# A change to a kernel

A Trainium2 kernel in raw Bass. Each change is traced through the code before it is run; then its result is given, and at the end why.

## The inputs

From the reference program:

~~~python
kernel_name = 'mk_decoder_preln_d1_seqx_r8_6a9439'
~~~

The reference program's inputs, by name, type and shape:

~~~text
x: float32 [4, 256, 128]
ctx_1024: float32 [4, 64, 128]
L0_attn_w_qkv: float32 [128, 384]
L0_attn_ln_w: float32 [128]
L0_attn_w_proj: float32 [128, 128]
L0_xattn_ln_gamma: float32 [128]
L0_xattn_ln_beta: float32 [128]
L0_xattn_w_q: float32 [128, 1024]
L0_xattn_w_kv: float32 [128, 2048]
L0_xattn_w_out: float32 [1024, 128]
L0_xattn_b_out: float32 [128]
L0_xattn_gate: float32 [1]
L0_ffn_router_w: float32 [16, 128]
L0_ffn_bias: float32 [16]
L0_ffn_gate_w: float32 [16, 128, 128]
L0_ffn_up_w: float32 [16, 128, 128]
L0_ffn_down_w: float32 [16, 128, 128]
L0_ffn_sh_gate_w: float32 [128, 256]
L0_ffn_sh_up_w: float32 [128, 256]
L0_ffn_sh_down_w: float32 [256, 128]
~~~

## The kernel

This version passes the check below. Parts that the changes do not touch are left out, as marked.

~~~python
from contextlib import ExitStack
import concourse.bass as bass
from concourse import mybir
F32 = mybir.dt.float32
F32R = mybir.dt.float32r
ALU = mybir.AluOpType
ACT = mybir.ActivationFunctionType
AX = mybir.AxisListType
P = 128
QUAD = 32
def decoder_layer(
    nc: bass.Bass,
# ... lines 13 to 33 left out
):
    B, T, D = x_in.shape
    NT = B * T // P
    TPB = T // P
    LS = 32
    HD = 8
    H1 = D // HD
    NR = 4
    NG = P // LS
    HR = H1 // NR
    VA = HR * (HD + 1)
    CTX = ctx_in.shape[1]
    INNER = w_q.shape[1]
    DH = 64
    H2 = INNER // DH
    NPAIR = H2 // 2
    E, _, F = gate_w.shape
    NSH = sh_gate_w.shape[1] // F
    NE = E + NSH
    NGRP = 4
    EPG = E // NGRP
    TOPK = 4
    CHUNK = 512
# ... lines 57 to 62 stand in the diff
    assert D == P and F == P and CTX == 64 and HR == 4 and NR * QUAD == P and LS == QUAD
    with ExitStack() as ctx:
        def sb(name, shape, dt=F32):
            return ctx.enter_context(nc.sbuf_tensor(name, shape, dt))
        def sem(name):
            return ctx.enter_context(nc.semaphore(name))
        wide = ctx.enter_context(nc.psum_tensor("banks", [P, 8, 512], F32))
        bank = [wide[:, i, :] for i in range(8)]
        wqkv_sb = sb("wqkv_sb", [P, 3 * D])
        wproj_sb = sb("wproj_sb", [P, D])
        wq_sb = sb("wq_sb", [P, INNER])
        wkv_sb = sb("wkv_sb", [P, 2 * INNER])
        wout_sb = sb("wout_sb", [P, NPAIR, D])
# ... lines 76 to 78 left out
        row = sb("row", [CTX, D])
        biasrow = sb("biasrow", [CTX, D])
        rowb = sb("rowb", [P, E + 1])
        rw_sb = sb("rw_sb", [E, D])
        rwT = sb("rwT", [P, E])
        ctx_sb = sb("ctx_sb", [P, 2, D])
# ... lines 85 to 91 stand in the diff
        hmask = sb("hmask", [P, HR])
        half = sb("half", [P, 2])
        tgate = sb("tgate", [P, 1])
        x = sb("x", [P, NT, D])
        stats1 = sb("stats1", [P, NT, 6])
        stats = sb("stats", [P, 3, 2, 6])
        mv = sb("mv", [P, 3, NT, 2])
# ... lines 99 to 114 stand in the diff
        s1 = sb("s1", [P, 2, NR, HR * LS])
        mx1 = sb("mx1", [P, 2, H1])
# ... lines 117 to 121 left out
        ctxT = sb("ctxT", [P, B, CTX])
        wqT = sb("wqT", [P, NPAIR, D])
# ... lines 124 to 136 stand in the diff
        eneg = sb("eneg", [P, NT, E])
        score = sb("score", [P, NT, E])
        biased = sb("biased", [P, NT, E])
        r_a = sb("r_a", [P, NT, E])
        r_b = sb("r_b", [P, NT, E])
        r_c = sb("r_c", [P, NT, E])
# ... lines 143 to 147 left out
        wsum = sb("wsum", [P, NT])
        combine = sb("combine", [P, NT, E])
# ... lines 150 to 156 stand in the diff
        small_l = sem("small_loaded")
        rowb_l = sem("rowb_loaded")
# ... lines 159 to 165 left out
        gu_l = [sem(f"gu_loaded{i}") for i in range(RING)]
        dn_l = sem("dn_loaded")
        stored = sem("stored")
# ... lines 169 to 219 left out
        sub2_s = sem("sub2")
# ... lines 221 to 225 left out
        p2Tc_s = sem("p2T_copied")
        o2_s = sem("out2")
        res2_s = sem("residual2")
        wsplit_hi = sem("w_hi")
        wsplit_lo = sem("w_lo")
        x3T_s = sem("x3T_copied")
        x3hi_s = sem("x3hi")
        x3lo_s = sem("x3lo")
        lg_s = sem("logits")
        eneg_s = sem("exp_logits")
        route = sem("route_step")
        comb_s = sem("combine_ready")
        h_s = sem("h_done")
# ... lines 239 to 244 stand in the diff
        XB = [bank[n] for n in (2, 3, 4, 5)]
        PV, P1T = bank[4], bank[5]
        FOLD = 6
# ... lines 248 to 261 stand in the diff
            1: ([("A", 0)], [("kv", 4)]),
            2: ([("kv", 5)], [("A", 1)]),
# ... lines 264 to 274 left out
        STEPS = 2 * NT + 3
# ... lines 276 to 285 left out
        def copies_before(u, banks=None):
# ... lines 287 to 292 left out
        def _(sp):
            xt = x_in.rearrange("b (n p) d -> b p n d", p=P)
            def load_expert(e, slot):
                ed = bass.ds(e, 1)
                sp.dma_start(gu_w[:, slot, 0, :], gate_w[ed].rearrange("e d f -> (e d) f")).then_inc(gu_l[slot], 16)
                sp.dma_start(gu_w[:, slot, 1, :], up_w[ed].rearrange("e d f -> (e d) f")).then_inc(gu_l[slot], 16)
# ... lines 299 to 303 left out
            sp.dma_start(ctx_sb[:, :, :], ctx_in.rearrange("(n c) s d -> (c s) n d", c=2)).then_inc(ctx_l, 16)
            sp.dma_start(wq_sb[:, :], w_q).then_inc(wq_l, 16)
            sp.dma_start(wkv_sb[:, :], w_kv).then_inc(wkv_l, 16)
            sp.dma_start(rowb[:, E:E + 1], gate.partition_broadcast(P)).then_inc(rowb_l, 16)
            sp.dma_start(rowb[:, 0:E], router_bias.partition_broadcast(P)).then_inc(rowb_l, 16)
            sp.dma_start(row[:, :], b_out.partition_broadcast(CTX)).then_inc(row_l, 16)
            sp.dma_start(gamma_col[:, :], gamma.rearrange("(p o) -> p o", o=1)).then_inc(small_l, 16)
            sp.dma_start(beta_col[:, :], beta.rearrange("(p o) -> p o", o=1)).then_inc(small_l, 16)
            sp.dma_start(wproj_sb[:, :], w_proj).then_inc(wproj_l, 16)
            sp.dma_start(wout_sb[:, :, :], w_out.rearrange("(j p) d -> p j d", p=P)).then_inc(wout_l, 16)
            sp.dma_start(rw_sb[:, :], router_w).then_inc(rw_l, 16)
            for n in range(NSH):
                sp.dma_start(gu_w[:, n, 0, :], sh_gate_w[:, n * F:(n + 1) * F]).then_inc(gu_l[n], 16)
                sp.dma_start(gu_w[:, n, 1, :], sh_up_w[:, n * F:(n + 1) * F]).then_inc(gu_l[n], 16)
# ... lines 318 to 334 stand in the diff
            engine.wait_ge(rs2_s, t + 1)
            engine.tensor_tensor(p2[:, t % 4, :, :], p2[:, t % 4, :, :],
                                 rs2[:, t % 2, :].unsqueeze(2).to_broadcast([P, H2, CTX]), ALU.mult).then_inc(pn2_s, 1)
        @block.gpsimd
        def _(pool):
            def norm_scale(n, t, scale, eps):
                pool.wait_ge(mv_s[n], t + 1)
                pool.tensor_scalar(ve[:, n, t, :], mv[:, n, t, 1:2], scale, eps, ALU.mult, ALU.add).then_inc(ve_s[n], 1)
                pool.tensor_scalar(nmean[:, n, t, :], mv[:, n, t, 0:1], -1.0, 0.0,
                                   ALU.mult, ALU.add).then_inc(nm_s[n], 1)
# ... lines 345 to 387 left out
            def value_ones():
                pool.wait_ge(vbd_zero, 2)
                pool.wait_ge(rqk_s, 3)
                for h in range(HR):
                    pool.memset(vbd[QUAD * h:QUAD * (h + 1), :, :, :, h, HD:HD + 1], 1.0).then_inc(vbd_one, 1)
# ... lines 393 to 395 left out
            def bias_times_gate():
                pool.wait_ge(row_l, 16)
                pool.wait_ge(tg_r, 1)
                pool.tensor_scalar(biasrow[:, :], row[:, :], tgate[0:CTX, :], 0.0, ALU.mult, ALU.add).then_inc(bias_g, 1)
            def add_bias():
                pool.wait_ge(bias_g, 1)
# ... lines 402 to 407 stand in the diff
                                   zero_col[:, :].unsqueeze(2).to_broadcast([P, 2, F]), ALU.add).then_inc(wsplit_hi, 1)
                pool.wait_ge(wsplit_hi, n + 1)
                pool.tensor_tensor(gu_lo[:, slot, :, :], gu_w[:, slot, :, :], gu_hi[:, slot, :, :].bitcast(F32),
                                   ALU.subtract).then_inc(wsplit_lo, 1)
# ... lines 412 to 422 left out
            for i in range(STEPS):
                if 2 <= i < NT + 2:
                    norm_scale(1, i - 2, 1.0 + LN_EPS, LN_EPS * LN_EPS)
# ... lines 426 to 431 stand in the diff
                    add_bias()
                if i == NT:
                    norm_p2(pool, 0)
                if NT + 3 <= i < 2 * NT + 3:
                    norm_scale(2, i - NT - 3, 1.0, LN_EPS)
# ... lines 437 to 450 stand in the diff
                sc.wait_ge(xT_s[0], p + 1)
                sc.copy(xnT[:, p, :], XA[p][:, 0:2 * P]).then_inc(xnT_s, 1)
            def square(p):
# ... lines 454 to 456 left out
                sc.activation(sq[:, p % 2, :, :, :].rearrange("p a n d -> p (a n d)"), XB[p], ACT.Square).then_inc(sq_s, 1)
            def copy_q(p):
                sc.copy(q_raw[:, p, :, :], XB[p].rearrange("p (a n d) -> p a n d", a=2, n=2)[:, :, 0, :]).then_inc(q_s, 1)
            def copy_qT(p):
                sc.wait_ge(qTp_s, p + 1)
                sc.copy(qT[:, p, :], XA[p][:, 0:2 * P]).then_inc(qT_s, 1)
            def copy_v(p):
# ... lines 464 to 466 left out
                for h in range(HR):
                    hs = slice(QUAD * h, QUAD * (h + 1))
                    last = sc.copy(vbd[hs, 2 * p:2 * p + 2, :, :, h, 0:HD].rearrange("p t g r d -> p (t g r) d"),
# ... lines 470 to 490 left out
            def copy_fold(u, part=None):
                kind, j = u
# ... lines 493 to 497 left out
                elif kind == "wq":
                    sc.activation(wqT[:, :, :].rearrange("p j d -> p (j d)"),
                                  wide[:, 4:6, :].rearrange("p n s -> p (n s)"), ACT.Copy,
                                  scale=float(DH) ** -0.5).then_inc(f_copied, 1)
                elif kind == "kv":
                    sc.copy(kv_sb[:, j, :, :].rearrange("p m s -> p (m s)"),
                            bank[min(fold_banks(u))]).then_inc(f_copied, 1)
                elif kind == "A":
                    for n in range(2):
                        if n == part or part is None:
                            sc.copy(qk_fold[:, :, 4 * j + 2 * n:4 * j + 2 * n + 2, :].rearrange("p b n s -> p n b s"),
                                    bank[FOLD + n].rearrange("p (n b s) -> p n b s", n=2, b=B)
                                    ).then_inc(f_copied if n else half_s, 1)
                elif kind == "x2":
                    if j == 0:
                        sc.wait_ge(small_l, 32)
                    sc.activation(xn2T[:, j, :], T1[:, XN2COL:XN2COL + 2 * P], ACT.Identity, scale=gamma_col[:, :],
                                  bias=beta_col[:, :]).then_inc(f_copied, 1)
                elif kind == "rw":
                    sc.copy(rwT[:, :], T1[:, RWCOL:RWCOL + E]).then_inc(f_copied, 1)
# ... lines 518 to 523 stand in the diff
                                          scale=tgate[:, :]).then_inc(f_copied if n else half_s, 1)
            def exp2(t):
                p = p2[:, t % 4, :, :].rearrange("p h k -> p (h k)")
                sc.wait_ge(sub2_s, t + 1)
                sc.activation(p, p, ACT.Exp).then_inc(p2_s, 1)
            def copy_p2T(t):
                for n in range(2):
                    sc.wait_ge(p2T_s, 2 * t + n + 1)
# ... lines 532 to 542 stand in the diff
                    sc.wait_ge(x3lo_s, t - 1)
                    sc.wait_ge(lg_s, t - 1)
# ... lines 545 to 553 stand in the diff
            sc.copy(vbd[:, NT // 2:NT, :, :, :, :].rearrange("p t g r h d -> p (t g r h d)"),
                    zero_col[:, 0:1].to_broadcast([P, NT // 2 * NG * NR * VA])).then_inc(vbd_zero, 1)
# ... lines 556 to 602 left out
            for i in range(NT + 1, STEPS):
                for u in units_of(i, 0):
# ... lines 605 to 624 stand in the diff
                dve.wait_ge((res1_s, res2_s)[n - 1], t + 1)
                dve.bn_stats(stats[:, n, t % 2, :], x[:, t, :]).then_inc(bn_s[n], 1)
# ... lines 627 to 721 left out
            def residual2(t):
                dve.wait_ge(o2_s, t + 1)
                dve.wait_ge(xn_s[1], t + 1)
                dve.tensor_tensor(x[:, t, :], OUT2[:, 0:D], x[:, t, :], ALU.add).then_inc(res2_s, 1)
            def split_x3(t):
                dve.wait_ge(x3hi_s, t + 1)
                dve.tensor_tensor(x3lo[:, t * P:(t + 1) * P], x3T[:, t % 2, :],
                                  x3hi[:, t * P:(t + 1) * P].bitcast(F32), ALU.subtract).then_inc(x3lo_s, 1)
# ... lines 730 to 733 left out
                dve.wait_ge(route, step[0])
            def views(ts):
# ... lines 736 to 742 stand in the diff
                dve.wait_ge(rowb_l, 32)
                then(dve.tensor_scalar(r_a[:, ts, :], eneg[:, ts, :], 1.0, None, ALU.add))
                then(dve.reciprocal(score[:, ts, :], r_a[:, ts, :]))
                then(dve.tensor_tensor(biased[:, ts, :], score[:, ts, :],
                                       rowb[:, 0:E].unsqueeze(1).to_broadcast(ev), ALU.add))
                quads = biased[:, ts, :].rearrange(by_group, g=NGRP)
                sums = pair_sums[:, ts, :, :]
                n_tiles = ts.stop - ts.start
                dve.tensor_tensor(sums[:, :, :, 0:3], quads[:, :, :, 1:4],
                                  quads[:, :, :, 0:1].to_broadcast([P, n_tiles, NGRP, 3]), ALU.add).then_inc(route, 1)
                dve.tensor_tensor(sums[:, :, :, 3:5], quads[:, :, :, 2:4],
                                  quads[:, :, :, 1:2].to_broadcast([P, n_tiles, NGRP, 2]), ALU.add).then_inc(route, 1)
# ... lines 755 to 757 left out
            def choose_groups(ts):
# ... lines 759 to 781 left out
            def choose_experts(ts):
                for t in range(ts.start, ts.stop):
                    dve.max(top8[:, t, :], r_a[:, t, :]).then_inc(route, 1)
                step[0] += ts.stop - ts.start
                dve.wait_ge(route, step[0])
                ev = [P, ts.stop - ts.start, E]
                least = top8[:, ts, TOPK - 1:TOPK].to_broadcast(ev)
                dve.tensor_tensor(r_b[:, ts, :], r_a[:, ts, :], least, ALU.is_gt).then_inc(route, 1)
                step[0] += 1
                then(dve.tensor_tensor(biased[:, ts, :], r_a[:, ts, :], least, ALU.is_equal))
                dve.tensor_reduce(need[:, ts], r_b[:, ts, :], AX.X, ALU.add).then_inc(route, 1)
                step[0] += 1
                then(dve.tensor_tensor_scan(r_c[:, ts, :].rearrange("p t e -> p (t e)"),
                                            keep[:, ts, :].rearrange("p t e -> p (t e)"),
                                            biased[:, ts, :].rearrange("p t e -> p (t e)"), 0.0, ALU.mult, ALU.add))
                then(dve.tensor_tensor(r_c[:, ts, :], r_c[:, ts, :], need[:, ts].unsqueeze(2).to_broadcast(ev),
                                       ALU.add))
            def expert_weights(ts):
                ev = [P, ts.stop - ts.start, E]
                then(dve.scalar_tensor_tensor(out=r_c[:, ts, :], in0=r_c[:, ts, :], scalar=TOPK + 0.5, in1=biased[:, ts, :],
                                              op0=ALU.is_lt, op1=ALU.mult))
                then(dve.tensor_tensor(r_b[:, ts, :], r_b[:, ts, :], r_c[:, ts, :], ALU.add))
                then(dve.tensor_tensor(r_b[:, ts, :], r_b[:, ts, :], score[:, ts, :], ALU.mult))
                then(dve.tensor_reduce(wsum[:, ts], r_b[:, ts, :], AX.X, ALU.add))
                then(dve.tensor_scalar(wsum[:, ts], wsum[:, ts], 1e-20, 1.0 / 2.5, ALU.add, ALU.mult))
# ... lines 807 to 820 stand in the diff
            norm_stats_pair(1)
            head_mask()
# ... lines 823 to 856 left out
            for i in range(NT + 2, STEPS):
# ... lines 858 to 864 left out
                if i == 2 * NT:
                    dve.wait_ge(zeroed, 6)
# ... lines 867 to 917 stand in the diff
                for _ in range(times):
                    pe.transpose(where[:, 0:P], ident[:, :], ident[:, :])
            def transpose_xn1(p):
# ... lines 921 to 923 left out
                for a in range(2):
                    last = pe.transpose(XA[p][:, a * P:(a + 1) * P], xn1[:, 2 * p + a, :], ident[:, :])
                last.then_inc(xT_s[0], 1)
            def project_qk(p):
# ... lines 928 to 932 left out
                for a in range(2):
                    last = pe.matmul(XB[p][:, 2 * a * D:2 * (a + 1) * D], xnT[:, p, a * P:(a + 1) * P],
                                     wqkv_sb[:, 0:2 * D], start=True, stop=True)
                last.then_inc(qk_s, 1)
            def transpose_q(p):
                pe.wait_ge(q_s, p + 1)
                for a in range(2):
                    last = pe.transpose(XA[p][:, a * P:(a + 1) * P], q_raw[:, p, a, :], ident[:, :])
                last.then_inc(qTp_s, 1)
            def project_v(p):
                pe.wait_ge(qT_s, p + 1)
                for a in range(2):
                    for h in range(HR):
                        wv = wqkv_sb[:, 2 * D:3 * D].rearrange("p (r h d) -> p r h d", r=NR, h=HR)[:, :, h, :]
                        for g in range(NG):
                            tok = slice(a * P + LS * g, a * P + LS * (g + 1))
                            last = pe.matmul(XA[p][QUAD * h:QUAD * (h + 1), 2 * P + tok.start:2 * P + tok.stop],
                                             xnT[:, p, tok], wv, start=True, stop=True)
                last.then_inc(v_s, 1)
            def transpose_k(p):
                pe.wait_ge(kn_s, p + 1)
                for a in range(2):
                    last = pe.transpose(XB[p][:, a * P:(a + 1) * P], kn[:, p, a, :], ident[:, :])
                last.then_inc(kTp_s, 1)
            def transpose_xn3(t):
                pe.wait_ge(xn_s[2], t + 1)
# ... lines 959 to 965 stand in the diff
                if t == 0:
                    pe.wait_ge(vbd_s, 2)
# ... lines 968 to 974 left out
                for g in range(NG):
                    for r in range(NR):
                        rows = slice(QUAD * r, QUAD * (r + 1))
                        last = pe.matmul(wide[QUAD * g:QUAD * (g + 1), r, 0:P],
# ... lines 979 to 981 left out
            def transpose_p1(t):
# ... lines 983 to 987 left out
                for r in range(NR):
                    last = pe.transpose(P1T[:, r * P:(r + 1) * P], p1[:, t % 2, r * P:(r + 1) * P], ident[:, :])
                last.then_inc(p1T_s, 1)
            def values1(t):
# ... lines 992 to 999 left out
                for r in range(NR):
                    for g in range(NG):
                        last = pe.matmul(PV[QUAD * g:QUAD * (g + 1), r * VA:(r + 1) * VA],
# ... lines 1003 to 1014 left out
            def fold(u):
                kind, j = u
# ... lines 1017 to 1022 left out
                if kind == "ctx":
                    pe.wait_ge(ctx_l, 16)
                    for m in range(2):
                        last = pe.transpose(bank[7][:, m * P:(m + 1) * P], ctx_sb[:, m, :], ident[:, :])
# ... lines 1027 to 1047 left out
                elif kind == "rw":
                    pe.wait_ge(rw_l, 16)
                    last = pe.transpose(T1[:, RWCOL:RWCOL + E], rw_sb[:, :], ident[0:E, 0:E])
                elif kind == "A":
                    for pair, h, col in ((2 * j, 0, 0), (2 * j, 1, 1), (2 * j + 1, 0, 1), (2 * j + 1, 1, 0)):
                        hs = slice(DH * h, DH * (h + 1))
                        last = pe.matmul(bank[FOLD + h][:, col * B * CTX:(col + 1) * B * CTX], wqT[hs, pair, :],
                                         kv_sb[hs, pair, 0, :], start=True, stop=True)
                else:
                    if j == 0:
                        pe.wait_ge(wout_l, 16)
                    for h in range(2):
# ... lines 1060 to 1064 left out
                        for b in range(B):
                            bs = slice(b * CTX, (b + 1) * CTX)
                            for pair, c in ((2 * j, h), (2 * j + 1, 1 - h)):
                                last = pe.matmul(bank[FOLD + h][CTX * c:CTX * (c + 1), b * D:(b + 1) * D],
                                                 kv_sb[hs, pair, 1, bs], wout_sb[hs, pair, :], start=True, stop=True)
                last.then_inc(f_ready, 1)
            def scores2(t):
# ... lines 1072 to 1079 left out
                for n in range(2):
                    last = pe.matmul(wide[:, 2 * (t % 2) + n, :], xn2T[:, t // 2, t % 2 * P:(t % 2 + 1) * P], fold_b[:, n * 512:(n + 1) * 512],
                                     start=True, stop=True)
                last.then_inc(S2_s, 1)
            def transpose_p2(t):
# ... lines 1085 to 1090 left out
                for n in range(2):
                    for j in range(4):
                        m = 2 * (4 * n + j)
                        last = pe.transpose(PT2[n][:, j * P:(j + 1) * P],
                                            p2[:, t % 4, m:m + 2, :].rearrange("p h k -> p (h k)"), ident[:, :])
                    last.then_inc(p2T_s, 1)
            def output2(t, half_no):
                b = t // TPB
                pe.wait_ge(p2Tc_s, 2 * t + half_no + 1)
                if half_no == 0 and t == 0:
                    pe.wait_ge(bias_in, 1)
                if half_no == 0 and t >= 1:
                    pe.wait_ge(res2_s, t)
                for j in range(half_no * NPAIR // 2, (half_no + 1) * NPAIR // 2):
                    last = pe.matmul(OUT2[:, 0:D], p2T[:, j, :], vo_fold[:, j, b, :],
                                     start=(j == 0), stop=(j == NPAIR - 1))
                if half_no == 1:
# ... lines 1108 to 1132 stand in the diff
            keep_busy(3, XA[2])
            project_qk(0)
            transpose_xn1(1)
# ... lines 1136 to 1188 left out
            for i in range(NT + 2, STEPS):
                if i + 1 < 2 * NT:
                    scores2(i + 1 - NT)
                for u in units_of(i, 0):
# ... lines 1193 to 1242 stand in the diff
        "L0_ffn_sh_down_w"]
def kernel(**inputs):
# ... lines 1245 to 1258 left out
~~~

## The check

Each version is built for the chip and then run in the instruction-level simulator with its race detector on. The run must end, and the outputs must be finite and agree with the reference within bounds. A version can fail by a data race, a semaphore race, a deadlock, NaN or inf, wrong values, a read of memory that it has not written, or a refusal by the build. The simulator fills memory that was never written with NaN and refuses most reads of bytes that still belong to an earlier tile.

## Change 1, to the kernel above

~~~diff
--- before.py
+++ after.py
@@ -57,6 +57,7 @@
     NCH = B * T // CHUNK
     TPC = CHUNK // P
     RING = 4
+    SPREAD = 8
     LN_EPS = 1e-5
     RMS_EPS = 1e-6
     NEG = -3.0e38
@@ -85,7 +86,11 @@
         gu_w = sb("gu_w", [P, RING, 2, F])
         gu_hi = sb("gu_hi", [P, RING, 2, F], F32R)
         gu_lo = sb("gu_lo", [P, RING, 2, F], F32R)
-        dn_w = sb("dn_w", [P, NE, D])
+        dn_last = sb("dn_last", [P, D])
+        dn_hi = sb("dn_hi", [P, NE - 1, D], F32R)
+        dn_lo = sb("dn_lo", [P, NE - 1, D], F32R)
+        act_hi = sb("act_hi", [P, 3, CHUNK], F32R)
+        act_lo = sb("act_lo", [P, 3, CHUNK], F32R)
         ident = sb("ident", [P, P])
         causal4 = sb("causal4", [P, HR, LS])
         headsel = sb("headsel", [P, H1])
@@ -99,16 +104,14 @@
         ve = sb("ve", [P, 3, NT, 1])
         rstd = sb("rstd", [P, 3, NT, 1])
         xn2 = sb("xn2", [P, NT, D])
+        kn = xn2[:, :, :].rearrange("p (b a) d -> p b a d", a=2)
         xn3 = sb("xn3", [P, 2, D])
         act = sb("act", [P, 4, CHUNK])
         xn1 = act[:, 0:2, :].rearrange("p a (b d) -> p (a b) d", d=D)
         xnT = act[:, 2:4, :].rearrange("p a (b q) -> p (a b) q", q=2 * P)
-        sq = sb("sq", [P, 2, 2, 2, D])
         ss = sb("ss", [P, B, 4])
         ms = sb("ms", [P, B, 4])
         rqk = sb("rqk", [P, B, 2, 2])
-        q_raw = sb("q_raw", [P, B, 2, D])
-        kn = sb("kn", [P, B, 2, D])
         qT = sb("qT", [P, B, 2 * P])
         kbd = sb("kbd", [P, NT, NG, HR, LS])
         vbd = sb("vbd", [P, NT, NG, NR, HR, HD + 1])
@@ -124,13 +127,17 @@
         kv_sb = sb("kv_sb", [P, NPAIR, 2, B * CTX])
         qk_fold = sb("qk_fold", [P, B, H2, CTX])
         vo_fold = sb("vo_fold", [P, NPAIR, B, D])
-        xn2T = sb("xn2T", [P, B, 2 * P])
+        vo_rows = vo_fold[:, :, :, :].rearrange("p j b d -> p (j b) d")
+        dn_w = vo_rows[:, 0:NE - 1, :]
+        q_raw = vo_rows[:, NE:NE + 2 * B, :].rearrange("p (b a) d -> p b a d", a=2)
+        xn2T = qT
         kbd_rows = kbd[:, :, :, :, :].rearrange("p t g h k -> p (t g h k)")
         mx2 = sb("mx2", [P, 2, H2])
         p2 = kbd_rows.rearrange("p (n h k) -> p n h k", n=4, k=CTX)
         sum2 = sb("sum2", [P, 2, H2])
         rs2 = sb("rs2", [P, 2, H2])
         p2T = sb("p2T", [P, NPAIR, P])
+        sq = p2T[:, :, :].rearrange("p (s a n) d -> p s a n d", s=2, a=2)
         x3T = sb("x3T", [P, 2, P])
         x3hi = sb("x3hi", [P, NT * P], F32R)
         x3lo = sb("x3lo", [P, NT * P], F32R)
@@ -150,7 +157,12 @@
         zero_col = sb("zero_col", [P, 2])
         keep = sb("keep", [P, NT, E])
         nmean = sb("nmean", [P, 3, NT, 1])
-        sil = sb("sil", [P, 2, CHUNK])
+        sil = s1[:, :, :, :].rearrange("p s r q -> p s (r q)")
+        act_more = qk_fold[:, :, :, :].rearrange("p b h s -> p (b h s)").rearrange("p (n q) -> p n q", q=CHUNK)
+        spread = vbd[:, :, :, :, :, :].rearrange("p t g r h d -> p (t g r h d)")[:, 0:SPREAD * CHUNK].rearrange(
+            "p (n q) -> p n q", q=CHUNK)
+        combT = wq_sb[0:E, :]
+        ysum = wout_sb[:, :, :].rearrange("p j d -> p (j d)").rearrange("p (c q) -> p c q", c=NCH)
         x_in_s = [sem(f"x_loaded{i}") for i in range(B)]
         wqkv_l = sem("wqkv_loaded")
         lnw_l = sem("lnw_loaded")
@@ -239,6 +251,16 @@
         u_s = sem("u_done")
         sil_s = sem("silu_done")
         g_s = sem("act_done")
+        dsplit_hi = sem("down_hi")
+        dsplit_lo = sem("down_lo")
+        combTp_s = sem("combine_transposed")
+        combT_s = sem("combT_copied")
+        spread_l = [sem(f"combine_spread{i}") for i in range(SPREAD)]
+        scale_s = sem("act_scaled")
+        ahi_s = sem("act_hi")
+        alo_s = sem("act_lo")
+        ysum_s = sem("sum_copied")
+        ysumT_s = sem("sum_transposed")
         y_s = sem("down_done")
         acc_s = sem("accumulated")
         XA = [bank[n] for n in (0, 1, 6, 7)]
@@ -248,14 +270,29 @@
         OUT2 = bank[4]
         PT2 = [bank[5], bank[6]]
         T1 = bank[7]
-        XN2COL, X3COL, LGCOL, RWCOL = 0, 2 * P, 3 * P, 3 * P + E
+        XN2COL, X3COL, LGCOL, RWCOL = 0, 2 * P, 3 * P, 3 * P
         YTCOL, PROJCOL = NR * VA, NR * VA + P
-        NK = NE * NCH
-        PEEL = NSH * NCH
-        TURN = RING * NCH
-        TURNS = E // RING
-        LEAD = PEEL + TURN // 2
-        ACC_LAG = PEEL * TPC - NT + (NCH - 1) * TPC
+        DOWN_SPLITS = {0: (0, 1), 1: (2, 3), 2: (4, 5), 3: (6,), 4: (7,), 5: (8,)}
+        UNITS = [("sh", 0, 0), ("sh", 1, 0), ("ex", 0, 0), ("sh", 0, 1), ("sh", 1, 1)]
+        UNITS += [("ex", e, 0) for e in range(1, RING)] + [("ex", e, 1) for e in range(RING)]
+        UNITS += [("ex", e, c) for e in range(RING, E) for c in range(NCH)]
+        NK = len(UNITS)
+        NS = NK - NCH
+        ROUTED = [k for k in range(NS) if UNITS[k][0] == "ex"]
+        def chunk(k):
+            return UNITS[k][2]
+        def weight_no(k):
+            kind, e, c = UNITS[k]
+            return e if kind == "sh" else NSH + e
+        def uses_over(n):
+            return max(k for k in range(NK) if weight_no(k) == n) + 1
+        def act_of(k):
+            return act[:, k % 8, :] if k % 8 < 4 else act_more[:, k % 8 - 4, :]
+        def units_of_chunk(c):
+            return [k for k in range(NS) if chunk(k) == c]
+        SUM = [bank[5], bank[6]]
+        SUMT = [bank[7], bank[4]]
+        LAST_BANKS = ((0, 0, 1, 1), (2, 3, 5, 6))
         units_before = [("ctx", 0), ("wq", 0), ("kv", 0), ("kv", 1)]
         units_at = {
             0: ([("kv", 2)], [("kv", 3)]),
@@ -318,17 +355,35 @@
             for e in range(RING - NSH):
                 load_expert(e, NSH + e)
             sp.dma_start(dn_w[:, 0:NSH, :], sh_down_w.rearrange("(e f) d -> f e d", f=F)).then_inc(dn_l, 16)
-            sp.dma_start(dn_w[:, NSH:NE, :], down_w.rearrange("e f d -> f e d")).then_inc(dn_l, 16)
-            with sp.Fori(0, TURNS - 1) as it:
-                for m in range(RING):
-                    sp.wait_ge(wsplit_lo, it * RING + (m + 1))
-                    load_expert(it * RING + (RING - NSH + m), m)
-            for n in range(TURNS * RING, NE):
+            sp.dma_start(dn_w[:, NSH:NE - 1, :], down_w[0:E - 1].rearrange("e f d -> f e d")).then_inc(dn_l, 16)
+            sp.dma_start(dn_last[:, :], down_w[E - 1:E].rearrange("e f d -> (e f) d")).then_inc(dn_l, 16)
+            def load_next(n):
                 sp.wait_ge(wsplit_lo, n - RING + 1)
                 load_expert(n - NSH, n % RING)
+            def spread_combine(j):
+                k = ROUTED[j]
+                e, c = UNITS[k][1], chunk(k)
+                sp.wait_ge(combT_s, c + 1)
+                if j >= SPREAD:
+                    sp.wait_ge(scale_s, j - SPREAD + 1)
+                sp.dma_start(spread[:, j % SPREAD, :],
+                             combT[e:e + 1, c * CHUNK:(c + 1) * CHUNK].unsqueeze(1).to_broadcast([1, P, CHUNK])).then_inc(spread_l[j % SPREAD], 16)
+            for n in range(RING, 2 * RING):
+                load_next(n)
+            for j in range(RING):
+                spread_combine(j)
+            load_next(2 * RING)
+            load_next(2 * RING + 1)
+            for j in range(RING, 2 * RING):
+                spread_combine(j)
+            for e in range(RING, E - 1):
+                spread_combine(2 * e)
+                spread_combine(2 * e + 1)
+                if e + RING + 2 < NE:
+                    load_next(e + RING + 2)
             ot = out.rearrange("b (n p) d -> (b n) p d", p=P)
-            for t in range(NT):
-                sp.wait_ge(acc_s, NT * E + t + 1)
+            for t in range(0, NT, 2):
+                sp.wait_ge(acc_s, t // TPC + 2 + t)
                 sp.dma_start(ot[t], x[:, t, :]).then_inc(stored, 16)
             sp.wait_ge(stored, 16 * NT)
         def norm_p2(engine, t):
@@ -402,6 +457,21 @@
                 pool.wait_ge(f_copied, unit_no[("VW", 0)] + 1)
                 pool.tensor_tensor(vo_fold[0:CTX, 0, :, :], vo_fold[0:CTX, 0, :, :],
                                    biasrow[:, :].unsqueeze(1).to_broadcast([CTX, B, D]), ALU.add).then_inc(bias_in, 1)
+            def split_down(m):
+                if m == 0:
+                    pool.wait_ge(dn_l, 48)
+                ws = slice(2 * m, min(2 * m + 2, NE - 1))
+                pool.tensor_tensor(dn_hi[:, ws, :], dn_w[:, ws, :],
+                                   zero_col[:, 0:ws.stop - ws.start].unsqueeze(2).to_broadcast([P, ws.stop - ws.start, D]),
+                                   ALU.add).then_inc(dsplit_hi, 1)
+                pool.wait_ge(dsplit_hi, m + 1)
+                pool.tensor_tensor(dn_lo[:, ws, :], dn_w[:, ws, :], dn_hi[:, ws, :].bitcast(F32),
+                                   ALU.subtract).then_inc(dsplit_lo, 1)
+            def scale_act(j):
+                k = ROUTED[j]
+                pool.wait_ge(g_s, k + 1)
+                pool.wait_ge(spread_l[j % SPREAD], 16 * (j // SPREAD + 1))
+                pool.tensor_tensor(act_of(k), act_of(k), spread[:, j % SPREAD, :], ALU.mult).then_inc(scale_s, 1)
             def split_weights(n, slot, turn):
                 pool.wait_ge(gu_l[slot], turn * 32 + 32)
                 pool.tensor_tensor(gu_hi[:, slot, :, :], gu_w[:, slot, :, :],
@@ -426,6 +496,8 @@
                     norm_apply(1, i - 2, xn2[:, i - 2, :])
                 if 3 <= i < 3 + RING:
                     split_weights(i - 3, i - 3, 0)
+                for m in DOWN_SPLITS.get(i, ()):
+                    split_down(m)
                 if i == 3 + RING - 1:
                     bias_times_gate()
                 if i == NT - 1:
@@ -437,14 +509,23 @@
                     norm_apply(2, i - NT - 3, xn3[:, (i - NT - 3) % 2, :])
                 if NT + 2 <= i < 2 * NT:
                     norm_p2(pool, i - NT - 1)
-            with pool.Fori(0, TURNS - 1) as it:
-                for m in range(RING):
-                    n = it * RING + (RING + m)
-                    pool.wait_ge(u_s, it * TURN + max(NCH * (m + 1), NSH + 1))
-                    split_weights(n, m, it + 1)
-            for n in range(TURNS * RING, NE):
-                pool.wait_ge(u_s, NCH * (n - RING + 1))
+            def split_next(n):
+                pool.wait_ge(u_s, uses_over(n - RING))
                 split_weights(n, n % RING, n // RING)
+            split_next(4)
+            split_next(5)
+            for j in range(RING):
+                scale_act(j)
+            split_next(6)
+            split_next(7)
+            scale_act(4)
+            split_next(8)
+            scale_act(5)
+            split_next(9)
+            for j in range(6, len(ROUTED)):
+                scale_act(j)
+                if j >= 9 and j % 2 == 1 and (j + 11) // 2 < NE:
+                    split_next((j + 11) // 2)
         @block.scalar
         def _(sc):
             def copy_xnT(p):
@@ -518,6 +599,7 @@
                 else:
                     if j == 0:
                         sc.wait_ge(tg_r, 1)
+                        sc.wait_ge(dsplit_lo, NE // 2)
                     for n in range(2):
                         if n == part or part is None:
                             sc.activation(vo_fold[:, 2 * j + n, :, :].rearrange("p b d -> p (b d)"), bank[FOLD + n], ACT.Copy,
@@ -532,11 +614,25 @@
                     if t >= 1:
                         sc.wait_ge(o2_s, t)
                     sc.copy(p2T[:, 4 * n:4 * n + 4, :].rearrange("p j q -> p (j q)"), PT2[n]).then_inc(p2Tc_s, 1)
-            def silu(k, j):
+            def silu(k):
                 sc.wait_ge(h_s, k + 1)
-                if j >= 2:
+                if k >= 2:
                     sc.wait_ge(g_s, k - 1)
-                sc.activation(sil[:, j % 2, :], bank[2 * (j % 2)], ACT.Silu).then_inc(sil_s, 1)
+                sc.activation(sil[:, k % 2, :], bank[2 * (k % 2)], ACT.Silu).then_inc(sil_s, 1)
+            def round_act(k):
+                if k in ROUTED:
+                    sc.wait_ge(scale_s, ROUTED.index(k) + 1)
+                else:
+                    sc.wait_ge(g_s, k + 1)
+                if k >= 3:
+                    sc.wait_ge(y_s, k - 2)
+                sc.copy(act_hi[:, k % 3, :], act_of(k)).then_inc(ahi_s, 1)
+            def copy_combT(c):
+                sc.wait_ge(combTp_s, c + 1)
+                sc.copy(combT[:, c * CHUNK:(c + 1) * CHUNK], bank[4][0:E, :]).then_inc(combT_s, 1)
+            def copy_sum(c):
+                sc.wait_ge(y_s, units_of_chunk(c)[-1] + 1)
+                sc.copy(ysum[:, c, :], SUM[c]).then_inc(ysum_s, 1)
             def copy_x3T(t):
                 sc.wait_ge(xT_s[2], t + 1)
                 if t >= 2:
@@ -545,9 +641,11 @@
                 sc.copy(x3T[:, t % 2, :], T1[:, X3COL:X3COL + P]).then_inc(x3T_s, 1)
                 sc.wait_ge(x3T_s, t + 1)
                 sc.copy(x3hi[:, t * P:(t + 1) * P], x3T[:, t % 2, :]).then_inc(x3hi_s, 1)
-            def exp_logits(t):
-                sc.wait_ge(lg_s, t + 1)
-                sc.activation(eneg[:, t, :], T1[:, LGCOL:LGCOL + E], ACT.Exp, scale=-1.0).then_inc(eneg_s, 1)
+            early, late = slice(0, TPC), slice(TPC, NT)
+            def exp_logits(ts):
+                sc.wait_ge(lg_s, ts.stop)
+                sc.activation(eneg[:, ts, :].rearrange("p t e -> p (t e)"), T1[:, LGCOL + ts.start * E:LGCOL + ts.stop * E],
+                              ACT.Exp, scale=-1.0).then_inc(eneg_s, 1)
             sc.dma_start(x[:, 1, :], x_in.rearrange("b (n p) d -> b p n d", p=P)[0][:, 1, :]).then_inc(x_in_s[0], 16)
             sc.dma_start(lnw_col[:, :], ln_w.rearrange("(p o) -> p o", o=1)).then_inc(lnw_l, 16)
             sc.wait_ge(zeroed, 1)
@@ -605,20 +703,49 @@
                     copy_fold(u)
                 if NT + 2 <= i < 2 * NT + 2:
                     copy_p2T(i - NT - 2)
-                if i == STEPS - 1:
-                    silu(0, 0)
-                    silu(1, 1)
+                if i == 2 * NT + 2:
+                    round_act(0)
+                    round_act(1)
                 if NT + 3 <= i:
                     copy_x3T(i - NT - 3)
                 if i < 2 * NT:
                     exp2(i - NT)
-                if NT + 3 <= i:
-                    exp_logits(i - NT - 3)
-            for k in range(2, PEEL):
-                silu(k, k)
-            with sc.Fori(0, TURNS) as it:
-                for j in range(PEEL, PEEL + TURN):
-                    silu(it * TURN + j, j)
+                if i == 2 * NT - 2:
+                    exp_logits(early)
+                if i == 2 * NT + 1:
+                    silu(0)
+                    silu(1)
+            exp_logits(late)
+            silu(2)
+            silu(3)
+            copy_combT(0)
+            silu(4)
+            for k in range(5, 10):
+                silu(k)
+                round_act(k - 3)
+            copy_combT(1)
+            silu(10)
+            round_act(7)
+            silu(11)
+            silu(12)
+            round_act(8)
+            round_act(9)
+            silu(13)
+            round_act(10)
+            round_act(11)
+            silu(14)
+            round_act(12)
+            round_act(13)
+            for k in range(15, NK):
+                silu(k)
+                if k - 1 < NS:
+                    round_act(k - 1)
+            copy_sum(0)
+            copy_sum(1)
+            ot = out.rearrange("b (n p) d -> (b n) p d", p=P)
+            for t in range(1, NT, 2):
+                sc.wait_ge(acc_s, t // TPC + 2 + t)
+                sc.dma_start(ot[t], x[:, t, :]).then_inc(stored, 16)
         @block.vector
         def _(dve):
             def norm_stats(n, t):
@@ -736,7 +863,7 @@
                 return (r_g[:, n, ts, :] for n in range(4))
             by_group = "p t (g a) -> p t g a"
             def group_scores(ts):
-                dve.wait_ge(eneg_s, ts.stop)
+                dve.wait_ge(eneg_s, 1 if ts.start == 0 else 2)
                 gs, rank, gsel, pen = views(ts)
                 ev = [P, ts.stop - ts.start, E]
                 dve.wait_ge(late_r, 1)
@@ -807,14 +934,17 @@
                 then(dve.reciprocal(wsum[:, ts], wsum[:, ts]))
                 dve.tensor_tensor(combine[:, ts, :], r_b[:, ts, :], wsum[:, ts].unsqueeze(2).to_broadcast(ev),
                                   ALU.mult).then_inc(comb_s, 1)
-            def multiply(k, j):
+            def multiply(k):
                 dve.wait_ge(sil_s, k + 1)
                 dve.wait_ge(u_s, k + 1)
-                if j >= 4:
-                    dve.wait_ge(y_s, k - 3)
-                dve.tensor_tensor(act[:, j % 4, :], sil[:, j % 2, :], bank[2 * (j % 2) + 1], ALU.mult).then_inc(g_s, 1)
-            parts = (group_scores, choose_groups, choose_experts, expert_weights)
-            early, late = slice(0, NT - 3), slice(NT - 3, NT)
+                if k >= 8:
+                    dve.wait_ge(alo_s, k - 7)
+                dve.tensor_tensor(act_of(k), sil[:, k % 2, :], bank[2 * (k % 2) + 1], ALU.mult).then_inc(g_s, 1)
+            def rest_act(k):
+                dve.wait_ge(ahi_s, k + 1)
+                dve.tensor_tensor(act_lo[:, k % 3, :], act_of(k), act_hi[:, k % 3, :].bitcast(F32),
+                                  ALU.subtract).then_inc(alo_s, 1)
+            early, late = slice(0, TPC), slice(TPC, NT)
             dve.memset(vbd[:, 0:NT // 2, :, :, :, :], 0.0).then_inc(vbd_zero, 1)
             norm_stats_pair(0)
             norm_apply_pair(0)
@@ -867,51 +997,62 @@
                     group_scores(early)
                 if i == 2 * NT + 1:
                     choose_groups(early)
-                if i == STEPS - 1:
-                    multiply(0, 0)
+                if i == 2 * NT + 2:
+                    rest_act(0)
+                    rest_act(1)
                 if NT + 3 <= i:
                     split_x3(i - NT - 3)
                 if i == 2 * NT + 1:
+                    multiply(0)
+                    multiply(1)
                     choose_experts(early)
-            multiply(1, 1)
-            def add_shared(c):
-                dve.wait_ge(y_s, (c + 1) * NSH)
-                dve.tensor_tensor(x[:, c * TPC:(c + 1) * TPC, :].rearrange("p t d -> p (t d)"), bank[4 + c],
-                                  x[:, c * TPC:(c + 1) * TPC, :].rearrange("p t d -> p (t d)"),
-                                  ALU.add).then_inc(acc_s, TPC)
-            def accumulate(k, j, e):
-                c = j % NCH
-                dve.wait_ge(y_s, k + 1)
-                dve.wait_ge(acc_s, k * TPC - ACC_LAG)
+            expert_weights(early)
+            multiply(2)
+            def add_sum(c):
+                dve.wait_ge(ysumT_s, c + 1)
+                xs = x[:, c * TPC:(c + 1) * TPC, :].rearrange("p t d -> p (t d)")
+                dve.tensor_tensor(xs, SUMT[c], xs, ALU.add).then_inc(acc_s, 1)
+            def accumulate(k):
+                c, e = chunk(k), UNITS[k][1]
                 for m in range(TPC):
                     t = c * TPC + m
-                    dve.scalar_tensor_tensor(out=x[:, t, :], in0=bank[4 + (j + 2) % 4][:, m * D:(m + 1) * D],
-                                             scalar=combine[:, t, bass.ds(e, 1)], in1=x[:, t, :],
+                    dve.wait_ge(y_s, NS + c * TPC + (m // 2 * 2 + 2 if c == 0 else m + 1))
+                    if m == 0:
+                        dve.wait_ge(acc_s, c * (TPC + 1) + 1)
+                    y = bank[LAST_BANKS[c][m]]
+                    y = y[:, m % 2 * D:(m % 2 + 1) * D] if c == 0 else y[:, 0:D]
+                    dve.scalar_tensor_tensor(out=x[:, t, :], in0=y, scalar=combine[:, t, e:e + 1], in1=x[:, t, :],
                                              op0=ALU.mult, op1=ALU.add).then_inc(acc_s, 1)
-            expert_weights(early)
-            multiply(2, 2)
+            multiply(3)
             group_scores(late)
-            multiply(3, 3)
+            multiply(4)
             choose_groups(late)
-            multiply(4, 4)
-            choose_experts(late)
-            multiply(5, 5)
-            expert_weights(late)
-            dve.wait_ge(comb_s, 2)
-            for c in range(NCH):
-                add_shared(c)
-            for k in range(PEEL + 2, LEAD):
-                multiply(k, k)
-                accumulate(k - 2, k - 2, (k - 2) // NCH - NSH)
-            with dve.Fori(0, TURNS - 1) as it:
-                for j in range(LEAD, LEAD + TURN):
-                    multiply(it * TURN + j, j)
-                    accumulate(it * TURN + (j - 2), j - 2, it * RING + ((j - 2) // NCH - NSH))
-            for k in range(NK - TURN + LEAD - PEEL, NK):
-                multiply(k, k)
-                accumulate(k - 2, k - 2, (k - 2) // NCH - NSH)
-            for k in range(NK - 2, NK):
-                accumulate(k, k, k // NCH - NSH)
+            for k in range(5, 10):
+                multiply(k)
+                rest_act(k - 3)
+                if k == 5:
+                    choose_experts(late)
+                if k == 6:
+                    expert_weights(late)
+            multiply(10)
+            rest_act(7)
+            multiply(11)
+            multiply(12)
+            rest_act(8)
+            rest_act(9)
+            multiply(13)
+            rest_act(10)
+            rest_act(11)
+            multiply(14)
+            rest_act(12)
+            rest_act(13)
+            for k in range(15, NK):
+                multiply(k)
+                if k - 1 < NS:
+                    rest_act(k - 1)
+            for k in range(NS, NK):
+                add_sum(chunk(k))
+                accumulate(k)
         @block.tensor
         def _(pe):
             def keep_busy(times, where):
@@ -959,7 +1100,9 @@
                 if t == 0:
                     pe.wait_ge(f_copied, len(units))
                 else:
-                    pe.wait_ge(eneg_s, t)
+                    pe.wait_ge(x3T_s, t)
+                if t == TPC:
+                    pe.wait_ge(eneg_s, 1)
                 pe.transpose(T1[:, X3COL:X3COL + P], xn3[:, t % 2, :], ident[:, :]).then_inc(xT_s[2], 1)
             def scores1(t):
                 p, a = t // 2, t % 2
@@ -1108,25 +1251,60 @@
                     last.then_inc(o2_s, 1)
             def logits(t):
                 pe.wait_ge(x3T_s, t + 1)
-                pe.matmul(T1[:, LGCOL:LGCOL + E], x3T[:, t % 2, :], rwT[:, :], start=True, stop=True).then_inc(lg_s, 1)
-            def gate_up(k, j, n):
-                c = j // NSH if j < PEEL else j % NCH
-                slot = j % NSH if j < PEEL else (j // NCH) % RING
-                pe.wait_ge(wsplit_lo, n + 1)
-                if j == 0 or j == NSH:
+                pe.matmul(T1[:, LGCOL + t * E:LGCOL + (t + 1) * E], x3T[:, t % 2, :], rwT[:, :], start=True, stop=True).then_inc(lg_s, 1)
+            def gate_up(k):
+                c, slot = chunk(k), weight_no(k) % RING
+                pe.wait_ge(wsplit_lo, weight_no(k) + 1)
+                if k == 0 or k == 3:
                     pe.wait_ge(x3lo_s, TPC * (c + 1))
-                if j < 2:
-                    pe.wait_ge(sub2_s, NT - 1 + j)
-                if j >= 2:
+                if k < 2:
+                    pe.wait_ge(sub2_s, NT - 1 + k)
+                else:
                     pe.wait_ge(g_s, k - 1)
                 cols = slice(c * CHUNK, (c + 1) * CHUNK)
-                h, u = bank[2 * (j % 2)], bank[2 * (j % 2) + 1]
+                h, u = bank[2 * (k % 2)], bank[2 * (k % 2) + 1]
                 pe.matmul(h, gu_lo[:, slot, 0, :], x3hi[:, cols], start=True, stop=False)
                 pe.matmul(h, gu_hi[:, slot, 0, :], x3lo[:, cols], start=False, stop=False)
                 pe.matmul(h, gu_hi[:, slot, 0, :], x3hi[:, cols], start=False, stop=True).then_inc(h_s, 1)
                 pe.matmul(u, gu_lo[:, slot, 1, :], x3hi[:, cols], start=True, stop=False)
                 pe.matmul(u, gu_hi[:, slot, 1, :], x3lo[:, cols], start=False, stop=False)
                 pe.matmul(u, gu_hi[:, slot, 1, :], x3hi[:, cols], start=False, stop=True).then_inc(u_s, 1)
+            def down(k):
+                c, n = chunk(k), weight_no(k)
+                pe.wait_ge(alo_s, k + 1)
+                if k == 0:
+                    pe.wait_ge(dsplit_lo, NE // 2)
+                    pe.wait_ge(p2Tc_s, 2 * NT)
+                first, last = k == units_of_chunk(c)[0], k == units_of_chunk(c)[-1]
+                pe.matmul(SUM[c], dn_lo[:, n, :], act_hi[:, k % 3, :], start=first, stop=False)
+                pe.matmul(SUM[c], dn_hi[:, n, :], act_lo[:, k % 3, :], start=False, stop=False)
+                pe.matmul(SUM[c], dn_hi[:, n, :], act_hi[:, k % 3, :], start=False, stop=last).then_inc(y_s, 1)
+            def transpose_combine(c):
+                pe.wait_ge(comb_s, c + 1)
+                if c == 0:
+                    pe.wait_ge(res2_s, NT)
+                else:
+                    pe.wait_ge(combT_s, c)
+                for m in range(TPC):
+                    last = pe.transpose(bank[4][0:E, m * P:(m + 1) * P], combine[:, c * TPC + m, :], ident[:, :])
+                last.then_inc(combTp_s, 1)
+            def transpose_sum(c):
+                pe.wait_ge(ysum_s, c + 1)
+                if c == 0:
+                    pe.wait_ge(eneg_s, 2)
+                for m in range(TPC):
+                    last = pe.transpose(SUMT[c][:, m * D:(m + 1) * D], ysum[:, c, m * P:(m + 1) * P], ident[:, :])
+                last.then_inc(ysumT_s, 1)
+            def down_last(k):
+                c = chunk(k)
+                pe.wait_ge(g_s, k + 1)
+                if c == NCH - 1:
+                    pe.wait_ge(ysum_s, NCH)
+                for m in range(TPC):
+                    y = bank[LAST_BANKS[c][m]]
+                    y = y[:, m % 2 * D:(m % 2 + 1) * D] if c == 0 else y[:, 0:D]
+                    pe.matmul(y, act_of(k)[:, m * P:(m + 1) * P], dn_last[:, :], start=True,
+                              stop=True).then_inc(y_s, 1)
             pe.wait_ge(ident_r, 1)
             keep_busy(17, T1)
             transpose_xn1(0)
@@ -1193,50 +1371,49 @@
                     fold(u)
                 if i < 2 * NT + 2:
                     transpose_p2(i - NT - 2)
-                if NT + 3 <= i:
+                if NT + 3 <= i < 2 * NT:
                     transpose_xn3(i - NT - 3)
                 if i < 2 * NT + 2:
                     output2(i - NT - 2, 0)
                     output2(i - NT - 2, 1)
+                if i == 2 * NT + 2:
+                    down(0)
+                    down(1)
+                if i >= 2 * NT:
+                    transpose_xn3(i - NT - 3)
                 if NT + 3 <= i:
                     logits(i - NT - 3)
-                if i >= 2 * NT and i < 2 * NT + 2:
-                    gate_up(i - 2 * NT, i - 2 * NT, i - 2 * NT)
-            def down_shared(k):
-                n, c = k % NSH, k // NSH
-                pe.wait_ge(g_s, k + 1)
-                if k == 0:
-                    pe.wait_ge(dn_l, 32)
-                    pe.wait_ge(eneg_s, NT)
-                    pe.wait_ge(res2_s, NT)
-                for m in range(TPC):
-                    last = pe.matmul(bank[4 + c][:, m * D:(m + 1) * D], act[:, k, m * P:(m + 1) * P], dn_w[:, n, :],
-                                     start=(n == 0 and m == 0), stop=(n == NSH - 1 and m == TPC - 1))
-                last.then_inc(y_s, 1)
-            def down(k, j, n):
-                pe.wait_ge(g_s, k + 1)
-                if j >= PEEL + 2:
-                    pe.wait_ge(acc_s, k * TPC - ACC_LAG - 2 * TPC)
-                for m in range(TPC):
-                    last = pe.matmul(bank[4 + (j + 2) % 4][:, m * D:(m + 1) * D], act[:, j % 4, m * P:(m + 1) * P],
-                                     dn_w[:, bass.ds(n, 1), :].rearrange("p o d -> p (o d)"), start=True, stop=True)
-                last.then_inc(y_s, 1)
-            for k in range(LEAD):
-                if k >= 2:
-                    gate_up(k, k, k % NSH if k < PEEL else k // NCH)
-                if 2 <= k < PEEL + 2:
-                    down_shared(k - 2)
-                if k >= PEEL + 2:
-                    down(k - 2, k - 2, (k - 2) // NCH)
-            with pe.Fori(0, TURNS - 1) as it:
-                for j in range(LEAD, LEAD + TURN):
-                    gate_up(it * TURN + j, j, it * RING + j // NCH)
-                    down(it * TURN + (j - 2), j - 2, it * RING + (j - 2) // NCH)
-            for k in range(NK - TURN + LEAD - PEEL, NK):
-                gate_up(k, k, k // NCH)
-                down(k - 2, k - 2, (k - 2) // NCH)
-            for k in range(NK - 2, NK):
-                down(k, k, k // NCH)
+                if i == 2 * NT - 1:
+                    gate_up(0)
+                if i == 2 * NT:
+                    gate_up(1)
+                if i == 2 * NT + 1:
+                    gate_up(2)
+            gate_up(3)
+            transpose_combine(0)
+            gate_up(4)
+            for k in range(5, 10):
+                gate_up(k)
+                down(k - 3)
+            transpose_combine(1)
+            gate_up(10)
+            down(7)
+            gate_up(11)
+            gate_up(12)
+            down(8)
+            down(9)
+            gate_up(13)
+            down(10)
+            down(11)
+            gate_up(14)
+            down(12)
+            for k in range(15, NK):
+                gate_up(k)
+                down(k - 2)
+            transpose_sum(0)
+            down_last(NS)
+            transpose_sum(1)
+            down_last(NS + 1)
 _INS = ["x", "ctx_1024", "L0_attn_w_qkv", "L0_attn_ln_w", "L0_attn_w_proj", "L0_xattn_ln_gamma", "L0_xattn_ln_beta",
         "L0_xattn_w_q", "L0_xattn_w_kv", "L0_xattn_w_out", "L0_xattn_b_out", "L0_xattn_gate", "L0_ffn_router_w",
         "L0_ffn_bias", "L0_ffn_gate_w", "L0_ffn_up_w", "L0_ffn_down_w", "L0_ffn_sh_gate_w", "L0_ffn_sh_up_w",
~~~

### Trace

1. Hunks in diff order.
 - `SPREAD = 8`.
 - `dn_w` shrinks to a view; `dn_last`, `dn_hi`, `dn_lo`, `act_hi`, `act_lo` are new.
 - `kn`, `q_raw`, `xn2T`, `sq`, `sil` become views of `xn2`, `vo_fold`, `qT`, `p2T`, `s1`.
 - `act_more`, `spread`, `combT`, `ysum` are views of `qk_fold`, `vbd`, `wq_sb`, `wout_sb`.
 - New semaphores; `LGCOL` and `RWCOL` both `3 * P`; a `UNITS` list replaces the loops.
 - SP: `load_next`, `spread_combine`, even stores. Pool: `split_down`, `scale_act`, new split order.
 - ACT: `round_act`, `copy_combT`, `copy_sum`, batched `exp_logits`, odd stores.
 - DVE: `rest_act`, `add_sum`, new `accumulate`. PE: `down` into banks 5 and 6, combine and sum transposes, `down_last`.

2. Sizes. `LAST_BANKS` has two chunks, so NCH=2, NT=8, TPC=4. The splits 0..8 with `dsplit_lo` at `NE // 2` fit NE=18, E=16, NSH=2. The old `sq` size over `p2T` gives NPAIR=8, H2=16, with B=4. UNITS: k0,1 = sh c0; k2 = ex0 c0; k3,4 = sh c1; k5..7 = ex1..3 c0; k8..11 = ex0..3 c1; k12..35 = ex4..15. NK=36, NS=34, ROUTED has 30 entries (j=0 is k2, otherwise k=j+4).

3. Do the views fit? `dn_w` takes rows 0..16 of 32 in `vo_rows`, `q_raw` rows 18..25; disjoint. `spread` needs 4096 of the 8·4·4·4·9 = 4608 words. `combT` is 16×1024 and `ysum` 2×512, both exact. LGCOL 384 + 8·16 = 512, the bank's end. Space: added 8704·2+512+6144·2 = 30208 bytes, removed 9216+5·4096 = 29696; growth is 512 bytes. The full total cannot be formed from the printed lines.

4. Are the old contents dead when overwritten? `vo_fold` is written by the VW copy, guarded by `sc.wait_ge(dsplit_lo, NE // 2)`, nine splits, so all `dn_w` reads are over; `q_raw` was read by PE transposes before the VW fold that `f_ready` announces. `kn` tile t feeds the k path that `scores1(t)` needs, and `xn2` tile t comes after that attention. `xn2T[:, j]` likewise follows tiles 2j and 2j+1. `act_more` is first written by `multiply(4)`, behind `u_s` 5 and so behind every `scores2` on PE; MATMULs complete in program order by the Trainium skill's TensorE page. `spread` and `combT` follow the attention phases by the same chain.

5. Could the VW wait close a cycle with Pool step 5, where split 8 sits? That step also needs `mv_s` for tile 3. VW's position in `units_at` is left out. The printed entries put kv4, kv5, A0 and A1 in steps 1 and 2, with more kv and A units to place, which suggests VW0 comes later. No printed line shows a cycle.

6. Routing in bank 7. Each `transpose_xn3(t)` waits `x3T_s >= t`, and `logits(t)` waits t+1, so PE does not write while ACT copies. `exp_logits(early)` runs at ACT i=14 after `lg_s` 4, and `logits(3)` is PE i=14. `transpose_xn3(4)` at i=15 waits `eneg_s` 1, so the bank read is over. The later read is covered by `eneg_s` 2 in `transpose_sum(0)`. The rw columns sharing 384 are copied before `f_copied` reaches all units.

7. Entry to the experts. `gate_up(0)` at i=15 needs `x3lo_s` 4 (DVE i=14) and `sub2_s` 7, which frees banks 0 and 1; `gate_up(1)` needs 8. At i=17 PE sends `gate_up(2)` behind g_s 1; DVE reaches `multiply(0)` after `split_x3(6)`, whose transpose PE sent earlier that step, and ACT's silu(0) needs only h_s 1. At i=18 `down(0)` needs alo_s 1; `round_act(0)` precedes `copy_x3T(7)` and `rest_act(0)` precedes `split_x3(7)`, so neither waits for PE's transpose 7, which stands behind `down`. Banks 5 and 6 are clear by `p2Tc_s` 16.

8. Weight ring. Uses end at u_s 4, 5, 9, 10, 11, 12 for weights 0..5. SP loads 4..7, spreads 0..3, loads 8, 9, spreads 4..7, then for e=4..14 two spreads and load e+6, reaching 17 at e=11. Pool splits 4, 5, scales 0..3, splits 6, 7, scale 4, split 8, scale 5, split 9, and later splits 10..17 after j=9..23. `gate_up(6)` needs split 4 and `gate_up(12)` split 6, which waits only u_s 9. For n≥10, split n waits u_s 2n−6 while its first use is k=2n. No cycle.

9. Does the first combine chain block? PE: gate 3, `transpose_combine(0)` on comb_s 1 and res2_s 8, gate 4, gate 5, down 2. DVE computes early weights before `multiply(2)`. ACT copies combT after silu 3; SP spreads; Pool waits u_s 5 and scales k2; ACT rounds 2 after silu 5; DVE rests 2 after multiply 5. It runs forward.

10. Middle trips. PE holds down 8 and 9 until after gate 12. ACT rounds 8 and 9 after silu 12, with y_s 6 and 7 already met by downs 5 and 6. Scale 4 needs combT_s 2, whose PE transpose precedes gate 10, and SP's loads 8 and 9 need only wsplit_lo 5 and 6. Gate 13 follows; round 11 wants y_s 9, i.e. down 8, already ahead. Round 13 wants down 10, sent before gate 14. In the tail, gate k with down k−2 against silu k, round k−1: round 14 wants y_s 12, down 11, done. The last `down(33)` is at k=35.

11. Buffers in the ring. `multiply(k)` for k≥8 waits alo_s k−7, which is rest k−8, the last reader of `act_of`. `act_hi` slot k%3 waits y_s k−2, meaning down k−3 is complete; `act_lo` is ordered behind that through `ahi_s`. Spread slot j%8 waits scale j−8. Each slot has its own DMA semaphore, in line with the DMA page's warning about two transfers in flight on one semaphore.

12. The last units. `copy_sum` waits y_s 33 and 34; PE at that point writes the other SUM bank or none. `down_last(34)` writes banks 0 and 1 after g_s 35, so silu and multiply of k34 are over; unit 35 uses 2, 3, 5, 6 after g_s 36 and ysum_s 2. DVE reads bank 0 only at y_s 36, after both its matmuls. acc_s runs 1, 2..5, 6, 7..10; the stores want 2..5 and 7..10, and `stored` totals 128. The removed `comb_s` 2 wait is replaced through PE: transpose, combT, scale, down, y_s.

13. Values. `dn` as stationary and act as moving give [D, tokens], accumulated with start only on the chunk's first unit, alone in its bank. The sum is transposed back and added. The routed act is scaled by its row of `combT`; shared units stay unscaled; expert 15 is scaled in `accumulate`. The three hi/lo products omit only lo·lo.

14. Operands: Pool touches no PSUM; each DVE instruction takes one PSUM tensor. The spread source is [1,128,512] with a repeated middle dimension against [128,512]; the DMA page lets a source repeat, and the Trainium skill does not say how the builder compares ranks.

15. Weighing: no printed line leaves an access unordered or a wait unmet. The open points are the spread DMA's rank and VW's hidden position. The riskiest new access is `vo_fold` over `dn_w`, closed by `sc.wait_ge(dsplit_lo, NE // 2)`. The forecast is a pass.

Verdict before the run: it passes the check (chance of passing: 83 in 100).

### Result

The version passed the check.

## Why change 1 passed

A near version failed with a data race:

~~~text
PsumBankConflict: PSUM bank conflict (core 0): DVE READ(banks) and the earlier PE WRITE(banks) both use PSUM bank 0, partitions 0-31, and nothing orders them: the earlier instruction is PE instruction #1095 and engine DVE is only synchronized with PE instructions through #1094.
Prior Instruction I-3316 :  PE Matmult out=[dt.float32@banks_set+128:[[4096, 128], [1, 128]]] in=[dt.float32@dn_last_set:[[128, 128], [1, 128]], dt.float32@act_set+1152:[[2048, 128], [1, 128]]] start_tensor_calc=True stop_tensor_calc=True tile_size=(128, 128) tile_position=(0, 0)  update:S[down_done]++1
[cut]
~~~

From that version to this one:

~~~diff
--- before.py
+++ after.py
@@ -1017,5 +1017,5 @@
                 for m in range(TPC):
                     t = c * TPC + m
-                    dve.wait_ge(y_s, NS + c * TPC + m + 1)
+                    dve.wait_ge(y_s, NS + c * TPC + (m // 2 * 2 + 2 if c == 0 else m + 1))
                     if m == 0:
                         dve.wait_ge(acc_s, c * (TPC + 1) + 1)
~~~

The break could most easily have come in the last units. For chunk 0 two token tiles share a bank: `LAST_BANKS = ((0, 0, 1, 1), (2, 3, 5, 6))`. PE issues one `down_last` matmul per tile, each with its own `y_s` increment, so with a wait per tile DVE could read columns 0 to 127 of bank 0 while PE writes columns 128 to 255.

The wait `(m // 2 * 2 + 2 if c == 0 else m + 1)` prevents this. With NS=34, tiles 0 and 1 wait for 36 and tiles 2 and 3 for 38, so both writes into the bank are complete. Chunk 1 has one bank per tile, so its waits 39 to 42 suffice.

The near version waited `NS + c * TPC + m + 1`, which is 35 for tile 0. Its message shows that gap: the write at `banks_set+128`, the m=1 columns of bank 0, is PE instruction #1095, and DVE is synchronized only through #1094. The same formula gives 37 for tile 2 while the m=3 write to bank 1 may be in flight; no run shows that pair.

The deciding rule is on the Trainium skill's PSUM page and in the message: two engines may not use one bank × 32-partition quadrant at the same time, even at disjoint columns. That this version is clean on a chip is not run.

The trace in hindsight. The forecast was right. Step 12 decided it with "DVE reads bank 0 only at y_s 36, after both its matmuls": 34 + 2 = 36 holds for m=0 and m=1. It did not work out bank 1 (38) or chunk 1 (39 to 42), which also hold.

Step 14 is false in "each DVE instruction takes one PSUM tensor": `rest_act` reads only SBUF, so the count is at most one.

Step 5 guessed VW's place from partly printed `units_at`, and step 4 rested on left-out attention lines. The pass settles, for the simulator, the doubts about VW's position and the rank of the spread DMA's source. Step 15 called the `vo_fold` overwrite riskiest; the near failure points to the shared bank of step 12.

To carry over. When a change puts several separately signalled matmul outputs into one PSUM bank × 32-partition quadrant, check that another engine's first read there waits for the last of those writes, or that the writes still to come wait for that read; a wait just for the write of its own columns is not enough.
